# A change to a kernel

A Trainium2 kernel in Tile for eight cores. Each change is traced through the code before it is run; then its result is given, and at the end why.

## The inputs

From the reference program:

~~~python
kernel_name = 'mk_recurrent_d1_jaxref_r8_c731ec'
~~~

The reference program's inputs, by name, type and shape, before any split over the cores:

~~~text
L0_attn_inputs: bfloat16 [32, 256, 128]
L0_attn_Wq: bfloat16 [128, 64]
L0_attn_Wk: bfloat16 [128, 64]
L0_attn_Wg1: bfloat16 [128, 16]
L0_attn_Wg2: bfloat16 [16, 64]
L0_attn_Wv: bfloat16 [128, 128]
L0_attn_Wg: bfloat16 [128, 128]
L0_attn_bg: bfloat16 [128]
L0_attn_Wo: bfloat16 [128, 128]
L0_ffn_router_w: bfloat16 [8, 128]
L0_ffn_w1: bfloat16 [8, 128, 256]
L0_ffn_w2: bfloat16 [8, 256, 128]
~~~

## The kernel

This version passes the check below.

~~~python
import numpy as np
import ml_dtypes
from concourse import mybir, bass
from concourse.libnrt import PhysicalAddress
from concourse.replica_groups import logical_to_physical_core_id, get_dma_mask_from_physical
BF = mybir.dt.bfloat16
F32 = mybir.dt.float32
F16 = mybir.dt.float16
U32 = mybir.dt.uint32
I32 = mybir.dt.int32
A = mybir.AluOpType
AF = mybir.ActivationFunctionType
X = mybir.AxisListType.X
NE = 8
LN_EPS = 1e-5
GN_EPS = 1e-5
def input_shard_spec():
    return {"L0_attn_inputs": (("core_a", "core_b", "hbm"), None, None)}
def _constants():
    ident = np.eye(128, dtype=np.float32)
    rep = np.zeros((4, 4, 4, 4, 4, 4, 8), np.float32)
    for k in range(4):
        for h in range(4):
            for c in range(4):
                rep[k, h, c, c, k, h, :] = 1.0
    rep = np.tile(rep.reshape(64, 512), (2, 1))
    selc = np.zeros((4, 4, 8, 4, 4, 4, 8), np.float32)
    for h in range(4):
        for c in range(4):
            selc[:, h, :, c, h, c, :] = np.eye(8, dtype=np.float32) - 0.125
    hsum = np.repeat(np.eye(16, dtype=np.float32), 8, axis=0)
    hrep = np.zeros((8, 16, 4, 16, 8), np.float32)
    for j in range(4):
        for h in range(16):
            hrep[j, h, j, h, :] = 1.0
    ctr = np.eye(128, dtype=np.float32) - 1.0 / 128
    rep = np.stack([rep * (np.arange(128) // 64 == s)[:, None] for s in range(2)], 1).reshape(128, 1024)
    rest = np.concatenate([ctr, selc.reshape(128, 512), hsum, hrep.reshape(128, 512)], axis=1).astype(ml_dtypes.bfloat16)
    full = np.concatenate([rep.astype(np.float16).view(np.uint16), rest.view(np.uint16)], axis=1)
    return ident.astype(ml_dtypes.bfloat16), full.view(ml_dtypes.bfloat16)
ORDER = """
ms0:POOL st0:DVE xTt1:PE pv0:POOL st1:DVE ln0:ACT rw1:PE xTc1:ACT xTt0:PE wuB:PE nb0:DVE ln1:ACT xnb0:DVE
xna0:POOL xTc0:ACT nb1:DVE rw2:DVE xna1:DVE rw3:PE xnb1:ACT pq:POOL xnTt0:PE rw4:DVE pz:POOL wg1:PE pv:POOL
wuC:PE xnTc0:ACT wg2:DVE xnTt1:PE pk1:POOL wg3:PE q0m:PE pk0:POOL xnTc1:ACT wg4:DVE v0m:PE ms1:POOL q0c:DVE
v0c:ACT qk1m:PE kg0:PE qk1c:ACT v1m:PE d0s:DMA ab0:DVE v1c:ACT kg1:PE lg:PE ab1:DVE pv1:POOL e10:ACT d1s:DMA
kvm1:PE e11:ACT r1:DVE r2:DVE l10:ACT kvm0:PE l11:ACT vc1:ACT gl0:DVE r3:POOL vc0:ACT gl1:DVE coll:POOL
gh0:ACT dk0:DMA kv00:DVE r4:ACT gm00:PE dv0:DMA gh1:ACT r5a:DVE H04:PE kv01:DVE dv1:DMA tab1:ACT r5b:POOL
gm01:PE sc00:DVE dk1:DMA r6:PE H01:PE G04:ACT gm03:PE r7:DVE sc01:DVE dwd:DMA gm02:PE H06:PE G01:ACT dq0:DMA
kv03:POOL kv02:DVE dq1:DMA H15:PE G06:ACT sc02:DVE H02:PE G15:ACT sc03:DVE gm12:PE H13:PE G02:ACT H11:PE
G13:ACT kv12:DVE kv10:POOL dwb00:DMA kv13:DVE gm10:PE dwb01:DMA sc12:DVE H14:PE G11:ACT kv11:POOL dwb11:DMA
gm13:PE dwb10:DMA H00:PE G14:ACT qs02:DVE qs01:DVE qs00:POOL qs03:DVE H05:PE G00:ACT sc13:DVE qs12:POOL O0:PE
G05:ACT sc10:DVE H12:PE sq0:ACT gm11:PE W01:POOL W00:DVE G12:ACT H03:PE sc11:DVE V0:PE Y00:PE G03:ACT H07:PE
qs10:DVE oe0:ACT W02:POOL qs13:DVE Y01:PE G07:ACT qs11:DVE H17:PE W04:DVE O1:PE W05:DVE G17:ACT n10:DVE
W07:POOL W03:DVE H10:PE sq1:ACT H16:PE n20:DVE G10:ACT W06:DVE V1:PE Y04:PE n40:DVE oe1:DVE G16:ACT Y05:PE
W17a:POOL n11:DVE n50:DVE n21:DVE Z1:PE n60:DVE n41:DVE Y07:PE tab2:ACT n80:DVE n51:DVE W14a:DVE W15a:POOL
Z0:PE W10:DVE Y06:PE Bt0:PE zs0:ACT Y02:PE W12:POOL Bc0:DVE n61:DVE zs1:ACT B0:PE gr0:DVE Y03:PE n81:DVE
og0:DVE Bt1:PE ye0:ACT W14b:DVE sp0:PE Bc1:DVE W11:POOL Y10:PE W13:DVE si0:ACT se0:ACT B1:PE gr1:DVE Y14a:PE
Y17a:PE sg0:DVE Y13:PE fin0:DVE W16b:DVE Y15a:PE send0:POOL W15b:DVE Y12:PE W17b:POOL W16a:DVE Y11:PE og1:DVE
Y16a:PE sp1:PE si1a:ACT Y16b:PE sg1a:DVE Y14b:PE Y17b:PE fin1a:DVE Y15b:PE send1a:POOL si1b:ACT sg1b:DVE
fin1b:DVE send1:POOL
""".split()
def kernel(tc, ins, outs):
    nc = tc.nc
    out = outs[0] if isinstance(outs, (list, tuple)) else outs
    w = {k.replace("L0_attn_", "").replace("L0_ffn_", "f_"): v for k, v in ins.items()}
    c_id, c_rest = _constants()
    idram = nc.inline_tensor(c_id, name="ident")
    cdram = nc.inline_tensor(c_rest, name="consts")
    PE, V, S_, G, D = nc.tensor, nc.vector, nc.scalar, nc.gpsimd, nc.sync
    ENG = {"DVE": V, "POOL": G}
    with (
        tc.sbuf_pool(name="sb", bufs=1) as sb,
        tc.sbuf_pool(name="wk", bufs=2) as wk,
        tc.psum_pool(name="ps", bufs=1) as ps,
        tc.tile_pool(name="dr", bufs=1, space=bass.MemoryType.DRAM) as dr,
        tc.manual_schedule(),
    ):
        P = {}
        def bank(key, dt=F32, shape=(128, 512), tag="m", bufs=3):
            P[key] = ps.tile(list(shape), dt, name=tag, tag=tag, bufs=bufs)
            return P[key]
        def T(name, shape, dt=BF):
            return sb.tile(list(shape), dt, name=name)
        tord = lambda ap: ap.rearrange("q (p j) -> q j p", j=4)
        nat = lambda ap: ap.rearrange("q (j p) -> q j p", j=4)
        b8 = lambda ap: ap.unsqueeze(2).to_broadcast([128, 8, 8])
        flat = lambda t: t.rearrange("p c t -> p (c t)")
        flat3 = lambda t: t.rearrange("d a b c -> d (a b c)")
        rows = lambda a: a.rearrange("(r c) t -> r (c t)", c=4)
        recv = [T(f"recv{i}", (128, 8, 512)) for i in range(2)]
        fin = [T(f"fin{i}", (128, 4, 128)) for i in range(2)]
        xt = T("xt", (128, 2, 4, 128))
        ident = T("ident", (128, 128))
        cst = T("cst", (128, 1152))
        hst = T("hst", (128, 1040))
        nT = [T(f"nT{u}", (64, 128)) for u in range(2)]
        rep = cst[:, 0:1024].bitcast(F16).rearrange("p (s c q) -> p s c q", s=2, c=4)
        ctr = cst[:, 1024:1152]
        sel = hst[:, 0:512].rearrange("p (c q) -> p c q", c=4)
        hsum = hst[:, 512:528]
        hrep = hst[0:64, 528:1040].rearrange("p (j q) -> p j q", j=4)
        wkk = T("wkk", (128, 64))
        wv = T("wv", (128, 128))
        wq = T("wq", (128, 64))
        wg1 = T("wg1", (128, 16))
        wg2 = T("wg2", (16, 64))
        rw = T("rw", (8, 128))
        w1s = T("w1s", (128, NE, 256))
        w2s = T("w2s", (128, NE, 2, 128))
        wg = T("wg", (128, 128))
        bg = T("bg", (128, 1))
        bgf = T("bgf", (128, 1), F32)
        wo = T("wo", (128, 128))
        warm = T("warm", (128, 512))
        wkr = T("wkr", (128, 2, 4, 4, 8))
        wvr = T("wvr", (128, 2, 4, 4, 8))
        wqkp = T("wqkp", (128, 2, 64))
        wvp = T("wvp", (128, 128))
        st = T("st", (128, 8, 6), F32)
        mv = T("mv", (128, 8, 2), F32)
        rstd = T("rstd", (128, 8), F32)
        nb = T("nb", (128, 8), F32)
        lnv = T("lnv", (128, 8), F32)
        xn = T("xn", (128, 2, 4, 128))
        xT = T("xT", (128, 2, 512))
        xnT = T("xnT", (128, 2, 512))
        rwT = T("rwT", (128, 8))
        rT = T("rT", (128, 2, 8))
        wg1T = T("wg1T", (16, 128))
        w12 = T("w12", (128, 64))
        ab = [T(f"ab{u}", (128, 256), F32) for u in range(2)]
        gl = [T(f"gl{u}", (128, 256), F32) for u in range(2)]
        gh = [T(f"gh{u}", (128, 256), F16) for u in range(2)]
        ls = T("ls", (128, 8, 8), F32)
        mx = T("mx", (128, 8, 8), F32)
        le = T("le", (128, 8, 8), F32)
        ge = T("ge", (128, 8, 8), F32)
        dd = T("dd", (128, 8), F32)
        wr = T("wr", (128, 2, 8, 4))
        wT = T("wT", (64, 128))
        wb = T("wb", (128, 2, 8, 512))
        vr = [T(f"vr{u}", (128, 4, 512)) for u in range(2)]
        kr = [T(f"kr{u}", (128, 4, 512)) for u in range(2)]
        qr = [T(f"qr{u}", (128, 4, 512)) for u in range(2)]
        qkv = T("qkv", (128, 4, 512))
        S = [T(f"S{u}", (128, 4, 512)) for u in range(2)]
        hb = {}
        sq = [T(f"sq{u}", (128, 4, 128)) for u in range(2)]
        gz = [T(f"gz{u}", (128, 4, 128)) for u in range(2)]
        gr = [T(f"gr{u}", (128, 4, 128)) for u in range(2)]
        ob = [T(f"ob{u}", (128, 4, 128)) for u in range(2)]
        se = T("se", (128, 4, 128))
        ogT = [T(f"ogT{u}", (128, 4, 128)) for u in range(2)]
        nv = [T(f"nv{u}", (128, 4, 16), F32) for u in range(2)]
        nr = [T(f"nr{u}", (128, 4, 16), F32) for u in range(2)]
        na = [T(f"na{u}", (128, 4, 16), F32) for u in range(2)]
        npp = [T(f"np{u}", (128, 4, 16), F32) for u in range(2)]
        nrb = [T(f"nrb{u}", (128, 4, 16)) for u in range(2)]
        ye = T("ye", (128, 4, 128), F32)
        g2 = [T(f"g2{u}", (128, 4, 128)) for u in range(2)]
        sg = [T(f"sg{u}", (128, 4, 128)) for u in range(2)]
        dq = [dr.tile([2, 128, 512], BF, name=f"dq{u}") for u in range(2)]
        wd = dr.tile([64, 128], BF, name="wd")
        xs = w["inputs"].rearrange("(u s) l d -> u (s l) d", u=2)
        for u in range(2):
            D.dma_start(out=xt[:, u], in_=xs[u].rearrange("(p j) d -> p j d", j=4))
        S_.dma_start(out=ident[:], in_=idram[:, :])
        S_.preload_act_table_set("natural_log_exp_and_others")
        G.dma_start(out=wv[:], in_=w["Wv"][:, :])
        G.dma_start(out=wkk[:], in_=w["Wk"][:, :])
        D.dma_start(out=rw[:], in_=w["f_router_w"][:, :])
        D.dma_start(out=wg1[:], in_=w["Wg1"][:, :])
        D.dma_start(out=wg2[:], in_=w["Wg2"][:, :])
        D.dma_start(out=cst[:], in_=cdram[:, 0:1152])
        D.dma_start(out=wq[:], in_=w["Wq"][:, :])
        D.dma_start(out=w1s[:], in_=w["f_w1"].rearrange("e d f -> d e f"))
        D.dma_start(out=wg[:], in_=w["Wg"][:, :])
        D.dma_start(out=bg[:], in_=w["bg"][:].unsqueeze(1))
        D.dma_start(out=wo[:], in_=w["Wo"][:, :])
        D.dma_start(out=w2s[:], in_=w["f_w2"].rearrange("e (p i) d -> p e i d", i=2))
        D.dma_start(out=hst[:], in_=cdram[:, 1152:2192])
        V.memset(warm[:], 0.0)
        wp = [ps.tile([128, 2, 512], F32, name=f"wp{i}", tag="h", bufs=2) for i in range(1)]
        X_ = {}
        def warm_up(n):
            for _ in range(n):
                PE.matmul(wp[0][:, 0], warm[:, 0:128], warm[:], start=True, stop=True)
        warm_up(6)
        X_["wuB"] = lambda e: warm_up(2)
        X_["wuC"] = lambda e: warm_up(2)
        def step(*names):
            def deco(f):
                for n in names:
                    X_[n] = f
                return f
            return deco
        def transposes(key, src):
            tp = bank(key, BF, (128, 4, 128))
            for j in range(4):
                PE.transpose(tp[:, j], src[:, j], ident[:])
        def evac(e, dst, src, scale=1.0):
            if e == "ACT":
                S_.activation(dst, src, AF.Copy, scale=scale)
            elif scale == 1.0:
                V.tensor_copy(dst, src)
            else:
                V.tensor_scalar(dst, src, scale, None, A.mult)
        k4 = wkk[:].rearrange("d (h c k) -> d c k h", h=4, c=4)
        v4 = wv[:].rearrange("d (h c v) -> d c h v", h=4, c=4)
        for c in range(2):
            X_[f"pk{c}"] = lambda e, c=c: G.tensor_copy(wkr[:, c], k4[:, c].unsqueeze(3).to_broadcast([128, 4, 4, 8]))
            X_[f"pv{c}"] = lambda e, c=c: G.tensor_copy(wvr[:, c], v4[:, c].unsqueeze(1).to_broadcast([128, 4, 4, 8]))
        @step("pq")
        def _(e):
            for i, t in enumerate((wq, wkk)):
                G.tensor_copy(wqkp[:, i].rearrange("d (k s) -> d k s", k=4), t[:].rearrange("d (s k) -> d k s", k=4))
        X_["pz"] = lambda e: G.tensor_copy(bgf[:], bg[:])
        @step("pv")
        def _(e):
            for h in range(4):
                G.tensor_copy(wvp[:, h * 32:h * 32 + 32].rearrange("d (v c) -> d v c", c=4), wv[:, h * 32:h * 32 + 32].rearrange("d (c v) -> d v c", c=4))
        for u in range(2):
            X_[f"xTt{u}"] = lambda e, u=u: transposes(f"xT{u}", xt[:, u])
            X_[f"xTc{u}"] = lambda e, u=u: evac(e, xT[:, u].rearrange("p (j t) -> p j t", j=4), P[f"xT{u}"][:])
            X_[f"xnTt{u}"] = lambda e, u=u: transposes(f"xnT{u}", xn[:, u])
            X_[f"xnTc{u}"] = lambda e, u=u: evac(e, xnT[:, u].rearrange("p (j t) -> p j t", j=4), P[f"xnT{u}"][:])
            def f_st(e, u=u):
                for j in range(4):
                    V.bn_stats(st[:, u * 4 + j], xt[:, u, j])
                for j in range(4):
                    V.bn_aggr(mv[:, u * 4 + j], st[:, u * 4 + j])
            X_[f"st{u}"] = f_st
            def f_ln(e, u=u):
                s4 = slice(u * 4, u * 4 + 4)
                S_.activation(lnv[:, s4], mv[:, s4, 1], AF.Ln, bias=LN_EPS)
                S_.activation(rstd[:, s4], lnv[:, s4], AF.Exp, scale=-0.5)
            X_[f"ln{u}"] = f_ln
            def f_nb(e, u=u):
                s4 = slice(u * 4, u * 4 + 4)
                V.scalar_tensor_tensor(nb[:, s4], mv[:, s4, 0], -1.0, rstd[:, s4], A.mult, A.mult)
            X_[f"nb{u}"] = f_nb
            for h, js in (("a", (0, 1)), ("b", (2, 3))):
                def f_xn(e, u=u, js=js):
                    for j in js:
                        k = u * 4 + j
                        if e == "ACT":
                            S_.activation(xn[:, u, j], xt[:, u, j], AF.Identity, bias=nb[:, k:k + 1], scale=rstd[:, k:k + 1])
                        else:
                            ENG[e].tensor_scalar(xn[:, u, j], xt[:, u, j], rstd[:, k:k + 1], nb[:, k:k + 1], A.mult, A.add)
                X_[f"xn{h}{u}"] = f_xn
            def f_kg(e, u=u):
                kg = bank(f"kg{u}", F32, (128, 256))
                xsq = xnT[:, u].rearrange("d (j s p) -> d s j p", j=4, s=2)
                for s in range(2):
                    PE.matmul(kg[s * 64:(s + 1) * 64], w12[:], xsq[:, s], start=True, stop=True)
            X_[f"kg{u}"] = f_kg
            def f_ab(e, u=u):
                if e == "ACT":
                    S_.activation(ab[u][:], P[f"kg{u}"][:], AF.Abs)
                else:
                    V.tensor_scalar(ab[u][:].bitcast(U32), P[f"kg{u}"][:].bitcast(U32), 0x7FFFFFFF, None, A.bitwise_and)
            X_[f"ab{u}"] = f_ab
            X_[f"e1{u}"] = lambda e, u=u: S_.activation(ab[u][:], ab[u][:], AF.Exp, scale=-1.0)
            X_[f"l1{u}"] = lambda e, u=u: S_.activation(ab[u][:], ab[u][:], AF.Ln, bias=1.0)
            def f_gl(e, u=u):
                V.scalar_tensor_tensor(tord(gl[u][:]), nat(P[f"kg{u}"][:]), 0.0, nat(ab[u][:]), A.min, A.subtract)
                V.memset(gl[u][:, 0:1], -1e6)
            X_[f"gl{u}"] = f_gl
            X_[f"gh{u}"] = lambda e, u=u: S_.activation(gh[u][:], gl[u][:], AF.Exp, scale=1.0 / 16)
        X_["rw1"] = lambda e: PE.transpose(bank("rw1", BF, (128, 8))[:], rw[:], ident[0:8, 0:8])
        X_["rw2"] = lambda e: V.tensor_copy(rwT[:], P["rw1"][:])
        X_["rw3"] = lambda e: PE.matmul(bank("rw3", F32, (128, 8))[:], ctr, rwT[:], start=True, stop=True)
        @step("rw4")
        def _(e):
            V.tensor_copy(rT[:, 0], P["rw3"][:])
            V.tensor_tensor(rT[:, 1], P["rw3"][:], rT[:, 0], A.subtract)
        X_["wg1"] = lambda e: PE.transpose(bank("wg1", BF, (16, 128))[:], wg1[:], ident[:])
        X_["wg2"] = lambda e: V.tensor_copy(wg1T[:], P["wg1"][:])
        X_["wg3"] = lambda e: PE.matmul(bank("wg3", F32, (128, 64))[:], wg1T[:], wg2[:], start=True, stop=True)
        X_["wg4"] = lambda e: V.tensor_copy(w12[:].rearrange("d (k s) -> d k s", k=4), P["wg3"][:].rearrange("d (s k) -> d k s", k=4))
        @step("lg")
        def _(e):
            lg = bank("lg", F32, (128, 8, 8), "y", 1)
            for u in range(2):
                for j in range(4):
                    for i in range(2):
                        PE.matmul(lg[:, u * 4 + j], xT[:, u, j * 128:(j + 1) * 128], rT[:, i], start=(u == 0 and j == 0 and i == 0), stop=(i == 1), skip_group_check=True)
        X_["r1"] = lambda e: V.tensor_tensor(ls[:], P["lg"][:], b8(rstd[:]), A.mult)
        @step("r2")
        def _(e):
            for k in range(8):
                V.max(mx[:, k], ls[:, k])
            V.tensor_tensor(ge[:], ls[:], b8(mx[:, :, 1]), A.is_ge)
        @step("r3")
        def _(e):
            ENG[e].tensor_tensor(dd[:], mx[:, :, 1], mx[:, :, 0], A.subtract)
            ENG[e].tensor_tensor(le[:], ls[:], b8(mx[:, :, 0]), A.subtract)
        @step("r4")
        def _(e):
            S_.activation(dd[:], dd[:], AF.Exp)
            S_.activation(le[:], le[:], AF.Exp)
        @step("r5a")
        def _(e):
            V.tensor_scalar(dd[:], dd[:], 1.0, None, A.add)
            V.reciprocal(dd[:], dd[:])
        @step("r5b")
        def _(e):
            ENG[e].tensor_tensor(ge[:], ge[:], le[:], A.mult)
            ENG[e].tensor_tensor(wr[:].rearrange("p u e j -> p u j e"), ge[:].rearrange("p (u j) e -> p u j e", u=2),
                                 b8(dd[:]).rearrange("p (u j) e -> p u j e", u=2), A.mult)
        X_["r6"] = lambda e: PE.transpose(bank("r6", BF, (64, 128))[:], wr[:].rearrange("p u e j -> p (u e j)"), ident[:])
        X_["r7"] = lambda e: V.tensor_copy(wT[:], P["r6"][:])
        X_["dwd"] = lambda e: D.dma_start(out=wd[:], in_=wT[:])
        for u in range(2):
            for i in range(2):
                X_[f"dwb{u}{i}"] = lambda e, u=u, i=i: D.dma_start(out=wb[:, u, i * 4:i * 4 + 4].rearrange("p e t -> p (e t)"),
                                                                  in_=wd[u * 32 + i * 16:u * 32 + i * 16 + 16].rearrange("r p -> (r p)").partition_broadcast(128))
        for c in range(4):
            def f_kvm(e, c=c):
                p = bank(f"kv{c}", F32, (128, 2, 512), "h", 2)
                PE.matmul(p[:, 1], flat3(wvr[:, c]), xnT[:, 0], start=True, stop=True)
                PE.matmul(p[:, 0], flat3(wkr[:, c]), xnT[:, 0], start=True, stop=True)
            X_[f"kvm{c}"] = f_kvm
            X_[f"vc{c}"] = lambda e, c=c: S_.activation(vr[0][:, c], P[f"kv{c}"][:, 1], AF.Copy, scale=0.5)
            X_[f"kv0{c}"] = lambda e, c=c: V.tensor_tensor(tord(kr[0][:, c]), nat(P[f"kv{c}"][:, 0]), nat(vr[0][:, c]), A.mult)
            for u in range(2):
                if u == 1 or c > 1:
                    X_[f"kv{u}{c}"] = lambda e, u=u, c=c: ENG[e].tensor_tensor(kr[u][:, c], kr[u][:, c], vr[u][:, c], A.mult)
        for u in range(2):
            cs = slice((2, 0)[u], 4)
            ts = slice(cs.start * 512, 2048)
            X_[f"q0m" if u == 0 else "qk1m"] = lambda e, u=u: PE.matmul(bank(f"qk{u}")[:], wqkp[:].rearrange("d i f -> d (i f)"), xnT[:, u], start=True, stop=True)
            X_[f"q0c" if u == 0 else "qk1c"] = lambda e, u=u: evac(e, tord(qkv[:, 2 * u]), nat(P[f"qk{u}"][:]))
            X_[f"v{u}m"] = lambda e, u=u: PE.matmul(bank(f"v{u}")[:], wvp[:], xnT[:, u], start=True, stop=True)
            X_[f"v{u}c"] = lambda e, u=u: evac(e, tord(qkv[:, 2 * u + 1]), nat(P[f"v{u}"][:]), 0.5)
            X_[f"d{u}s"] = lambda e, u=u: D.dma_start(out=dq[u][:].rearrange("i p t -> p i t"), in_=qkv[:, 2 * u:2 * u + 2])
            X_[f"dk{u}"] = lambda e, u=u, cs=cs, ts=ts: D.dma_start(out=flat(kr[u][:, cs]), in_=rows(dq[u][0, 64:128])[:, ts].unsqueeze(1).to_broadcast([16, 8, ts.stop - ts.start]))
            X_[f"dv{u}"] = lambda e, u=u, cs=cs, ts=ts: D.dma_start(out=flat(vr[u][:, cs]), in_=rows(dq[u][1])[:, ts].unsqueeze(0).to_broadcast([4, 32, ts.stop - ts.start]))
            X_[f"dq{u}"] = lambda e, u=u: D.dma_start(out=flat(qr[u][:]), in_=rows(dq[u][0, 0:64]).unsqueeze(1).to_broadcast([16, 8, 2048]))
        X_["tab1"] = lambda e: S_.preload_act_table_set("gelu_and_others")
        X_["tab2"] = lambda e: S_.preload_act_table_set("silu_and_others")
        for u in range(2):
            for c in range(4):
                def f_gm(e, u=u, c=c):
                    gp = bank(f"g{u}{c}")
                    for s in range(2):
                        PE.matmul(gp[:, s * 256:(s + 1) * 256], rep[:, s, c], gh[u][:], start=(s == 0), stop=True, skip_group_check=True)
                X_[f"gm{u}{c}"] = f_gm
                X_[f"sc{u}{c}"] = lambda e, u=u, c=c: V.tensor_tensor_scan(S[u][:, c], P[f"g{u}{c}"][:], kr[u][:, c], 0.0, A.mult, A.add)
                X_[f"qs{u}{c}"] = lambda e, u=u, c=c: ENG[e].tensor_tensor(S[u][:, c], S[u][:, c], qr[u][:, c], A.mult)
            for x in range(NE):
                def f_H(e, u=u, x=x):
                    hp = bank(f"h{u}{x}", F32, (128, 2, 512), "h", 2)
                    for i in range(2):
                        PE.matmul(hp[:, i], w1s[:, x, i::2], xnT[:, u], start=True, stop=True)
                X_[f"H{u}{x}"] = f_H
                def f_G(e, u=u, x=x):
                    hb[u, x] = T(f"hb{u}{x}", (128, 2, 512))
                    S_.activation(hb[u, x][:], P[f"h{u}{x}"][:], AF.Gelu)
                X_[f"G{u}{x}"] = f_G
                parts = {"": (0, 4)} if u == 0 or x < 4 else {"a": (0, 2), "b": (2, 4)}
                for h, (j0, j1) in parts.items():
                    t = slice(j0 * 128, j1 * 128)
                    X_[f"W{u}{x}{h}"] = lambda e, u=u, x=x, t=t: ENG[e].tensor_tensor(
                        hb[u, x][:, :, t], hb[u, x][:, :, t], wb[:, u, x, t].unsqueeze(1).to_broadcast([128, 2, t.stop - t.start]), A.mult)
                    def f_Y(e, u=u, x=x, js=range(j0, j1)):
                        if x == 0:
                            bank(f"y{u}", F32, (128, 4, 128), "y", 1)
                        for i in range(2):
                            for j in js:
                                PE.matmul(P[f"y{u}"][:, j], hb[u, x][:, i, j * 128:(j + 1) * 128], w2s[:, x, i], start=(x == 0 and i == 0 and j == 0), stop=(i == 1), skip_group_check=True)
                    X_[f"Y{u}{x}{h}"] = f_Y
            def f_O(e, u=u):
                op = bank(f"o{u}", F32, (128, 4, 128))
                for c in range(4):
                    PE.matmul(op[:], sel[:, c], tord(S[u][:, c]), start=(c == 0), stop=(c == 3))
            X_[f"O{u}"] = f_O
            X_[f"sq{u}"] = lambda e, u=u: S_.activation(sq[u][:], P[f"o{u}"][:], AF.Square)
            X_[f"oe{u}"] = lambda e, u=u: evac(e, ob[u][:], P[f"o{u}"][:], 0.375 * 8 ** 0.5)
            X_[f"Z{u}"] = lambda e, u=u: PE.matmul(bank(f"z{u}")[:], wg[:], xnT[:, u], start=True, stop=True)
            X_[f"zs{u}"] = lambda e, u=u: S_.activation(gz[u][:], nat(P[f"z{u}"][:]), AF.Silu, bias=bgf[:, 0:1])
            X_[f"gr{u}"] = lambda e, u=u: ENG[e].tensor_tensor(gr[u][:], ob[u][:], gz[u][:], A.mult)
            def f_V(e, u=u):
                vp = bank(f"v{u}_", F32, (128, 4, 16))
                for j in range(4):
                    PE.matmul(vp[:, j], sq[u][:, j], hsum, start=(j == 0), stop=True, skip_group_check=True)
            X_[f"V{u}"] = f_V
            I = lambda t: t[:].bitcast(I32)
            X_[f"n1{u}"] = lambda e, u=u: V.tensor_scalar(nv[u][:], P[f"v{u}_"][:], 8 * GN_EPS, None, A.add)
            X_[f"n2{u}"] = lambda e, u=u: V.tensor_scalar(I(nr[u]), I(nv[u]), -0.5, float(0x5F3759DF), A.mult, A.add)
            X_[f"n4{u}"] = lambda e, u=u: ENG[e].tensor_tensor(na[u][:], nr[u][:], nr[u][:], A.mult)
            X_[f"n5{u}"] = lambda e, u=u: ENG[e].tensor_tensor(na[u][:], na[u][:], nv[u][:], A.mult)
            X_[f"n6{u}"] = lambda e, u=u: V.scalar_tensor_tensor(npp[u][:], na[u][:], -10.0 / 3, na[u][:], A.add, A.mult)
            X_[f"n8{u}"] = lambda e, u=u: V.scalar_tensor_tensor(nrb[u][:], npp[u][:], 5.0, nr[u][:], A.add, A.mult)
            X_[f"Bt{u}"] = lambda e, u=u: PE.transpose(bank(f"bt{u}", BF, (64, 128))[:], nrb[u][:].rearrange("p j h -> p (j h)"), ident[:])
            X_[f"Bc{u}"] = lambda e, u=u: evac(e, nT[u][:], P[f"bt{u}"][:])
            def f_B(e, u=u):
                bp = bank(f"b{u}", F32, (128, 4, 128))
                for j in range(4):
                    PE.matmul(bp[:, j], hrep[:, j], nT[u][:], start=(j == 0), stop=True, skip_group_check=True)
            X_[f"B{u}"] = f_B
            X_[f"og{u}"] = lambda e, u=u: V.tensor_tensor(ogT[u][:], gr[u][:], P[f"b{u}"][:], A.mult)
            def f_sp(e, u=u):
                sp = bank(f"sp{u}", F32, (128, 4, 128))
                for j in range(4):
                    PE.matmul(sp[:, j], ogT[u][:, j], wo[:], start=(j == 0), stop=True, skip_group_check=True)
            X_[f"sp{u}"] = f_sp
        X_["ye0"] = lambda e: S_.copy(ye[:], P["y0"][:])
        X_["si0"] = lambda e: S_.activation(g2[0][:], ye[:], AF.Silu)
        X_["se0"] = lambda e: S_.copy(se[:], P["sp0"][:])
        X_["sg0"] = lambda e: ENG[e].tensor_tensor(sg[0][:], se[:], g2[0][:], A.mult)
        X_["fin0"] = lambda e: ENG[e].tensor_tensor(fin[0][:], sg[0][:], xt[:, 0], A.add)
        for i, x in enumerate("ab"):
            js = slice(2 * i, 2 * i + 2)
            X_[f"si1{x}"] = lambda e, js=js: S_.activation(g2[1][:, js], P["y1"][:, js], AF.Silu)
            X_[f"sg1{x}"] = lambda e, js=js: V.tensor_tensor(sg[1][:, js], P["sp1"][:, js], g2[1][:, js], A.mult)
            X_[f"fin1{x}"] = lambda e, js=js: V.tensor_tensor(fin[1][:, js], sg[1][:, js], xt[:, 1, js], A.add)
        X_["ms0"] = lambda e: ENG[e].memset(recv[0][:].bitcast(U32), 0)
        X_["ms1"] = lambda e: ENG[e].memset(recv[1][:].bitcast(U32), 0)
        orr = out.rearrange("(r u s) l d -> u r (s l d)", r=8, u=2)
        cc = None
        def send(n, u, js):
            src = fin[u][:, js].rearrange("p j d -> p (j d)")
            cols = slice(js.start * 128, js.stop * 128)
            for arm in tc.SwitchCoreId([mybir.EngineType.Pool, mybir.EngineType.SP]):
                rank = arm.logical % 8
                root = arm.logical - rank
                dphys = logical_to_physical_core_id(root, arm.node_id_4)
                if rank == 0:
                    if n == 0:
                        cc.wait_entry_barrier(synchronizes=[r[:] for r in recv])
                    tot = 0
                    for s in range(1, 8):
                        sphys = logical_to_physical_core_id(root + s, arm.node_id_4)
                        tot += bin(get_dma_mask_from_physical(sphys, dphys)).count("1")
                    cc.wait_inc(cc.sems[n], tot, acquire=[recv[u][:, :, cols]])
                    D.dma_start(out=orr[u][0].rearrange("(p f) -> p f", p=128)[:, cols], in_=src)
                    D.dma_start(out=orr[u][1:8].rearrange("r (p f) -> p r f", p=128)[:, :, cols], in_=recv[u][:, 1:8, cols])
                else:
                    pa = PhysicalAddress.from_phys(dphys, node_id=arm.node_id_4)
                    cc.remote_dma(recv[u][:, rank, cols], src, remote_sem=cc.sems[n], pid=pa.pnc, routing_id=pa.rid,
                                  dma_engine_mask=get_dma_mask_from_physical(int(arm) % 128, dphys))
        X_["send0"] = lambda e: send(0, 0, slice(0, 4))
        X_["send1a"] = lambda e: send(1, 1, slice(0, 2))
        X_["send1"] = lambda e: send(2, 1, slice(2, 4))
        names = [s.split(":") for s in ORDER]
        cut = [n for n, _ in names].index("coll")
        for n, e in names[:cut]:
            X_[n](e)
        with tc.collective(replica_groups=[list(range(8))], shared_outs=[r[:] for r in recv], sems=3) as cc:
            for n, e in names[cut + 1:]:
                X_[n](e)
~~~

## The check

Each version is built for the chip and then run in the instruction-level simulator with its race detector on. The run must end, and the outputs must be finite and agree with the reference within bounds. A version can fail by a data race, a semaphore race, a deadlock, NaN or inf, wrong values, a read of memory that it has not written, or a refusal by the build. The simulator fills memory that was never written with NaN and refuses most reads of bytes that still belong to an earlier tile. Tile gives a tile its slot at its first write; tiles of one tag take their slots in the order in which the code first writes them, while other ready work may be reordered; a deadlock over slots is found when the kernel is built.

## Change 1, to the kernel above

~~~diff
--- before.py
+++ after.py
@@ -38,26 +38,25 @@
     rest = np.concatenate([ctr, selc.reshape(128, 512), hsum, hrep.reshape(128, 512)], axis=1).astype(ml_dtypes.bfloat16)
     full = np.concatenate([rep.astype(np.float16).view(np.uint16), rest.view(np.uint16)], axis=1)
     return ident.astype(ml_dtypes.bfloat16), full.view(ml_dtypes.bfloat16)
-ORDER = """
-ms0:POOL st0:DVE xTt1:PE pv0:POOL st1:DVE ln0:ACT rw1:PE xTc1:ACT xTt0:PE wuB:PE nb0:DVE ln1:ACT xnb0:DVE
-xna0:POOL xTc0:ACT nb1:DVE rw2:DVE xna1:DVE rw3:PE xnb1:ACT pq:POOL xnTt0:PE rw4:DVE pz:POOL wg1:PE pv:POOL
-wuC:PE xnTc0:ACT wg2:DVE xnTt1:PE pk1:POOL wg3:PE q0m:PE pk0:POOL xnTc1:ACT wg4:DVE v0m:PE ms1:POOL q0c:DVE
-v0c:ACT qk1m:PE kg0:PE qk1c:ACT v1m:PE d0s:DMA ab0:DVE v1c:ACT kg1:PE lg:PE ab1:DVE pv1:POOL e10:ACT d1s:DMA
-kvm1:PE e11:ACT r1:DVE r2:DVE l10:ACT kvm0:PE l11:ACT vc1:ACT gl0:DVE r3:POOL vc0:ACT gl1:DVE coll:POOL
-gh0:ACT dk0:DMA kv00:DVE r4:ACT gm00:PE dv0:DMA gh1:ACT r5a:DVE H04:PE kv01:DVE dv1:DMA tab1:ACT r5b:POOL
-gm01:PE sc00:DVE dk1:DMA r6:PE H01:PE G04:ACT gm03:PE r7:DVE sc01:DVE dwd:DMA gm02:PE H06:PE G01:ACT dq0:DMA
-kv03:POOL kv02:DVE dq1:DMA H15:PE G06:ACT sc02:DVE H02:PE G15:ACT sc03:DVE gm12:PE H13:PE G02:ACT H11:PE
-G13:ACT kv12:DVE kv10:POOL dwb00:DMA kv13:DVE gm10:PE dwb01:DMA sc12:DVE H14:PE G11:ACT kv11:POOL dwb11:DMA
-gm13:PE dwb10:DMA H00:PE G14:ACT qs02:DVE qs01:DVE qs00:POOL qs03:DVE H05:PE G00:ACT sc13:DVE qs12:POOL O0:PE
-G05:ACT sc10:DVE H12:PE sq0:ACT gm11:PE W01:POOL W00:DVE G12:ACT H03:PE sc11:DVE V0:PE Y00:PE G03:ACT H07:PE
-qs10:DVE oe0:ACT W02:POOL qs13:DVE Y01:PE G07:ACT qs11:DVE H17:PE W04:DVE O1:PE W05:DVE G17:ACT n10:DVE
-W07:POOL W03:DVE H10:PE sq1:ACT H16:PE n20:DVE G10:ACT W06:DVE V1:PE Y04:PE n40:DVE oe1:DVE G16:ACT Y05:PE
-W17a:POOL n11:DVE n50:DVE n21:DVE Z1:PE n60:DVE n41:DVE Y07:PE tab2:ACT n80:DVE n51:DVE W14a:DVE W15a:POOL
-Z0:PE W10:DVE Y06:PE Bt0:PE zs0:ACT Y02:PE W12:POOL Bc0:DVE n61:DVE zs1:ACT B0:PE gr0:DVE Y03:PE n81:DVE
-og0:DVE Bt1:PE ye0:ACT W14b:DVE sp0:PE Bc1:DVE W11:POOL Y10:PE W13:DVE si0:ACT se0:ACT B1:PE gr1:DVE Y14a:PE
-Y17a:PE sg0:DVE Y13:PE fin0:DVE W16b:DVE Y15a:PE send0:POOL W15b:DVE Y12:PE W17b:POOL W16a:DVE Y11:PE og1:DVE
-Y16a:PE sp1:PE si1a:ACT Y16b:PE sg1a:DVE Y14b:PE Y17b:PE fin1a:DVE Y15b:PE send1a:POOL si1b:ACT sg1b:DVE
-fin1b:DVE send1:POOL
+ORDER = """ms1:POOL st0:DVE xTt1:PE pv1:POOL st1:DVE ln0:ACT pk0:POOL xTt0:PE pv:POOL xTc1:ACT rw1:PE wuB:PE nb0:DVE
+rw2:DVE ln1:ACT xna0:DVE xnb0:POOL xTc0:ACT nb1:DVE rw3:PE wg1:PE rw4:DVE xnb1:ACT wg2:DVE xnTt0:PE xna1:DVE
+pz:POOL pq:POOL lg:PE xnTc0:ACT pv0:POOL pk1:POOL wg3:PE wuC:PE r1:DVE ms0:POOL wg4:DVE r2:DVE xnTt1:PE v0m:PE
+xnTc1:ACT q0m:PE v0c:DVE q0c:ACT qk1m:PE r3:DVE kg0:PE qk1c:ACT kg1:PE d0s:DMA coll:POOL ab0:DVE r4:ACT v1m:PE
+ab1:DVE e10:ACT kvm0:PE v1c:DVE e11:ACT kvm1:PE l10:ACT r5a:DVE d1s:DMA l11:ACT r5b:POOL gl0:DVE vc0:ACT
+gl1:DVE vc1:ACT r6:PE kv00:DVE gh0:ACT dk0:DMA gh1:ACT r7:DVE gm01:PE kv01:DVE dv0:DMA H13:PE tab1:ACT dwd:DMA
+gm00:PE sc01:DVE gm11:PE dv1:DMA H17:PE G13:ACT dk1:DMA gm03:PE sc00:DVE H01:PE G17:ACT H14:PE G01:ACT
+kv03:DVE dwb00:DMA kv02:DVE gm02:PE dq0:DMA sc03:DVE H00:PE G14:ACT dq1:DMA dwb01:DMA H15:PE G00:ACT sc02:DVE
+dwb10:DMA gm10:PE dwb11:DMA H02:PE G15:ACT gm12:PE kv10:DVE kv11:POOL H10:PE G02:ACT kv12:DVE sc10:DVE
+kv13:POOL H03:PE G10:ACT gm13:PE sc12:DVE G03:ACT H05:PE W02:POOL Z0:PE W00:DVE G05:ACT H06:PE sc13:DVE Y00:PE
+G06:ACT H04:PE qs01:POOL qs00:DVE Y02:PE G04:ACT qs03:DVE sc11:DVE H16:PE qs02:POOL H12:PE G16:ACT qs12:DVE
+W01:POOL O0:PE qs10:DVE G12:ACT qs11:DVE qs13:DVE H07:PE W06:DVE sq0:ACT H11:PE G07:ACT W04:DVE W03:POOL V0:PE
+Y01:PE n10:DVE oe0:ACT n20:DVE O1:PE W05:DVE G11:ACT W10:DVE Y05:PE n40:DVE sq1:ACT W07:DVE Y03:PE n50:POOL
+tab2:ACT W15a:POOL W11:DVE V1:PE Y04:PE n60:DVE n11:DVE Y07:PE n80:DVE W13:POOL W14a:DVE zs0:ACT Bt0:PE
+n21:DVE Y06:PE Bc0:DVE n41:DVE gr0:DVE B0:PE ye0:ACT n51:DVE Z1:PE og0:DVE oe1:ACT Y10:PE W15b:POOL n61:DVE
+si0:ACT sp0:PE n81:DVE W17a:DVE Y11:PE se0:ACT W16a:DVE Bt1:PE W14b:POOL zs1:ACT Y13:PE sg0:DVE Bc1:DVE
+Y17a:PE fin0:DVE send0:POOL Y14a:PE gr1:DVE W17b:POOL B1:PE W12:DVE Y16a:PE Y15a:PE og1:DVE Y12:PE W16b:DVE
+sp1:PE si1a:ACT Y15b:PE sg1a:DVE Y14b:PE Y16b:PE fin1a:DVE Y17b:PE send1a:POOL si1b:ACT sg1b:DVE fin1b:DVE
+send1:POOL
 """.split()
 def kernel(tc, ins, outs):
     nc = tc.nc
~~~

### Trace

1. The diff has one hunk, the ORDER string.
   - It permutes names and changes some engine suffixes. No tile, shape or step body changes.
   - It affects PSUM tags `m` (3 slots of one bank), `h` (2 slots of two banks) and `y` (1 slot), which total 3+4+1 = 8 banks. It also affects the place of `coll`, the activation-table preloads, and the engines of `xna0`, `xnb0`, `r3`, `v0c`, `q0c`, `v1c`, `kv03`, `kv10`, `kv13`, `n50`, `oe1` and several `W` steps.

2. Is every old name still present once? The families were counted.
   - All eight `gm`, `sc` and `qs` are there. H appears as 13,17,01,14,00,15,02,10,03,05,06,04,16,12,07,11, sixteen in all, and G has the same sixteen.
   - W and Y each have 8 names for u=0, plus 10 to 13 and both halves of 14 to 17.
   - All `dwb`, `dk`, `dv`, `dq`, `ms`, `pk`, `pv`, `pz`, `pq`, `wuB`, `wuC`, both `tab` and three sends are present. Nothing is lost.

3. Does any early read come before its writer?
   - `xna0:DVE xnb0:POOL` follow `ln0` and `nb0`. `xnb1` and `xna1` follow `nb1`. `xnTt0` follows both halves of u=0, and `xnTt1` both halves of u=1.
   - `lg` moved forward. It reads `xT` (`xTc1`, `xTc0` earlier) and `rT` (`rw4` earlier).
   - `r1` reads all of `rstd`, complete after `ln1`.
   - `v0m` needs `wvp` (`pv` earlier), `q0m` needs `wqkp` (`pq` earlier), and `kg0` needs `w12` (`wg4` earlier).
   - `kvm0` needs `pv0`, `pk0`; `kvm1` needs `pv1`, `pk1`; all four are earlier. These reads close.

4. Tag `m`, first stretch: can a fourth tile be demanded while three are live in program order?
   - xT1, xT0; `xTc1` frees one; rw1; `rw2` and `xTc0` free both. rw3, wg1; `rw4`, `wg2` free. xnT0, `xnTc0`. wg3, `wg4`.
   - xnT1, v0; `xnTc1`; q0; `v0c`, `q0c`. qk1, kg0; `qk1c`; kg1; v1. Live are kg0, kg1, v1, which is three.
   - `v1c`, `gl0`, `gl1` all precede `r6`, so it starts from an empty tag.

5. Tag `m`, middle.
   - g01, g00; `sc01`; g11, g03 gives g00,g11,g03 = 3. `sc00`; g02 gives g11,g03,g02 = 3.
   - `sc03`, `sc02`; g10, g12 gives 3 with g11. `sc10`; g13 gives g11,g12,g13. `sc12`; z0 gives g11,g13,z0 = 3.
   - `sc13` and `sc11` come before `O0`. g11 is held long, yet its reader `sc11` depends only on `kv11` and `gm11`, both earlier.

6. Tag `m`, end.
   - z0,o0; `V0` makes 3. `n10` and `oe0` (with `sq0` earlier) precede `O1`: z0,o1. `V1` makes 3.
   - `n11` and `zs0` precede `Bt0`: o1,bt0. `Bc0`; b0; z1 gives o1,b0,z1 = 3.
   - `og0`, `oe1` precede `sp0`. `se0` precedes `Bt1`; `Bc1`, `zs1` precede `B1`; `og1` precedes `sp1`. The count never reaches four, so no slot cycle arises here.

7. Tags `h` and `y`.
   - The warm-up tile's last write is `wuC`, before `kvm0`. kv0 and kv1 end at `kv00` and `kv01`, both before `H13`.
   - H13,H17; `G13`; H01; `G17`; H14; `G01`; H00; `G14`; H15; `G00`; H02; `G15`; H10; `G02`; H03; `G10`,`G03`; H05; `G05`; H06; `G06`; H04; `G04`; H16,H12; `G16`,`G12`; H07,H11. The count is never above two.
   - `y`: lg ends at `r1`, long before `Y00`. All eight of Y00,02,01,05,03,04,07,06 precede `ye0`, which precedes `Y10`. No deadlock is left.

8. Does the accumulation start stay first? `start=(x == 0 and i == 0 and j == 0)` sits in `Y00` and `Y10`, and each is the first Y of its tile. The Trainium skill's PSUM page says that a first matmul clears the bits of the whole bank, so later ones overwrite once and then add. For u=1, `Y10 Y11 Y13 Y17a Y14a Y16a Y15a Y12` all precede `si1a`, and Y15b, Y14b, Y16b, Y17b precede `si1b`. Both halves are complete when read.

9. Middle dependencies.
   - `kv03`, `kv02` follow `dk0`, `dv0`. kv10, kv11, kv12, kv13 follow `dk1`, `dv1` and precede their `sc`.
   - Each `qs` follows its `sc` and `dq0` or `dq1`. `O0` follows qs01,00,03,02; `O1` follows qs12,10,11,13.
   - `d0s` follows `q0c`, `v0c`; `d1s` follows `qk1c`, `v1c`.
   - `r6` follows `r5b`; `dwd` follows `r7`; `dwb00` precedes `W02`, `dwb01` precedes `W06`, and `dwb10`, `dwb11` precede `W10` and `W15a`. Each Y follows its own W, for example W17b before Y17b.

10. Are the moved operands legal?
    - POOL gets `n50` (na, nv: SBUF fp32), `kv13` (kr, vr) and `xnb0` (xt, rstd, nb). None is PSUM, which the skill's GPSIMD page forbids.
    - `v0c` and `v1c` on DVE take `V.tensor_scalar` from PSUM into bf16 SBUF. `q0c` and `oe1` on ACT take Copy with a scale from PSUM into SBUF. Both branches exist in `evac`.
    - `r3:DVE` reads mx and ls, both SBUF. `ENG` holds only DVE and POOL, and no step reaches `ENG[e]` with ACT.

11. Activation tables: Exp and Ln work (`e1`, `l1`, `r4`, `gh1`) precedes `tab1`. The last Gelu, `G11`, and `sq1` precede `tab2`. Silu steps `zs0`, `si0`, `zs1`, `si1a`, `si1b` follow it. `oe1` now runs after `tab2` as Copy, a cheap function that the skill's ScalarE page says is in every set.

12. Collective: `ms1` is first and `ms0` comes before `coll`, so both `recv` buffers are zeroed before entry. More work (`ab0`, `kvm0`, `d1s`) lies inside, touching only local tiles. `send0` follows `fin0`, `send1a` follows `fin1a`, `send1` follows `fin1b`. Semaphores 0, 1, 2 keep their columns and counts. Rank 0 waits for peers whose sends depend on no later step of rank 0, so POOL's later `W17b` is only delayed.

13. Remaining chains: n1,n2,n4,n5,n6,n8 are in order for both u; `gr0` follows `zs0` and `oe0`, `gr1` follows `zs1` and `oe1`. `sg0` follows `se0` and `si0`. Cross-engine pairs inside these, such as DVE `n40` to POOL `n50`, are tracked tile accesses that receive semaphores.

14. No fault was met. The riskiest new access is the long hold of g11 and then z0 in tag `m`, with three live at `Z0`; `sc13` and `sc11` before `O0` close it. The forecast is a pass.

Verdict before the run: it passes the check (chance of passing: 94 in 100).

### Result

The version passed the check.

## Why change 1 passed

A near version deadlocked:

~~~text
concourse.bass_interp.DeadlockException: Deadlock detected!
Tile h_351 (needed by I-352, InstMatmult from kernel.py::321) is waiting for a slot of tag 'h' (without tag= or offset=, a tile's tag is its name) of pool 'ps' (bufs=2); all of that tag's slots are held by h_336, wp0_216.
If the tiles on a line above must be live at the same time, raise bufs= for their tag or give some of them another tag.
Core 0, ins I-353, InstMatmult from kernel.py::322 deadlocked waiting for instruction I-352, InstMatmult from kernel.py::321 to start in instruction I-353
[cut]
~~~

From that version to this one:

~~~diff
--- before.py
+++ after.py
@@ -39,24 +39,23 @@
     full = np.concatenate([rep.astype(np.float16).view(np.uint16), rest.view(np.uint16)], axis=1)
     return ident.astype(ml_dtypes.bfloat16), full.view(ml_dtypes.bfloat16)
-ORDER = """
-ms0:POOL st0:DVE pv:POOL xTt1:PE st1:DVE ln0:ACT pk1:POOL rw1:PE xTc1:ACT xTt0:PE pv0:POOL rw2:DVE nb0:DVE
-ln1:ACT rw3:PE wuB:PE xna0:POOL rw4:DVE nb1:DVE xnb0:DVE xnb1:ACT pk0:POOL wg1:PE xna1:DVE xnTt0:PE pv1:POOL
-pq:POOL wg2:DVE xTc0:ACT xnTc0:DVE xnTt1:PE ms1:POOL wg3:PE xnTc1:ACT lg:PE v1m:PE r1:DVE wg4:DVE qk1m:PE
-v1c:ACT kg1:PE qk1c:DVE pz:POOL kg0:PE ab1:ACT kvm0:PE ab0:ACT r2:DVE d1s:DMA e11:ACT kvm1:PE e10:ACT l11:ACT
-r3:POOL wuC:PE l10:ACT gl1:DVE vc1:ACT q0m:PE gl0:DVE v0m:PE r4:ACT gh1:ACT r5a:DVE kv01:DVE gh0:ACT r5b:POOL
-vc0:ACT gm00:PE q0c:DVE dk1:DMA coll:POOL H15:PE tab1:ACT dv1:DMA kv00:DVE r6:PE H07:PE v0c:DVE G15:ACT
-gm12:PE r7:DVE sc00:DVE d0s:DMA gm10:PE dwd:DMA H00:PE G07:ACT dq1:DMA gm01:PE H12:PE G00:ACT sc01:DVE H13:PE
-G12:ACT H02:PE G13:ACT kv12:DVE kv13:POOL gm13:PE kv11:DVE H06:PE G02:ACT sc12:DVE dk0:DMA kv10:POOL dv0:DMA
-H17:PE G06:ACT sc13:DVE dq0:DMA gm11:PE dwb00:DMA H11:PE G17:ACT qs12:POOL dwb01:DMA sc10:DVE dwb11:DMA H01:PE
-G11:ACT qs13:POOL dwb10:DMA gm02:PE sc11:DVE H14:PE G01:ACT qs10:POOL gm03:PE H04:PE G14:ACT kv03:DVE kv02:DVE
-qs11:DVE H05:PE G04:ACT sc02:DVE qs01:POOL O1:PE G05:ACT sc03:DVE qs02:POOL H03:PE sq1:ACT H10:PE G03:ACT
-qs00:DVE W00:POOL V1:PE Z0:PE qs03:DVE n11:DVE O0:PE G10:ACT W05:DVE W06:DVE H16:PE sq0:ACT W01:POOL W04:DVE
-oe1:ACT Y00:PE G16:ACT W03:DVE V0:PE Y05:PE n10:DVE n21:DVE Y03:PE oe0:ACT n20:DVE n41:DVE n40:DVE W07:DVE
-tab2:ACT Y06:PE n50:POOL n51:POOL n60:DVE Y04:PE W16a:POOL W02:DVE Y01:PE n80:DVE W10:DVE zs0:ACT Bt0:PE
-W11:POOL Y07:PE Bc0:DVE n61:DVE gr0:DVE B0:PE n81:DVE Y02:PE og0:DVE Bt1:PE Z1:PE ye0:ACT W13:DVE sp0:PE
-W15b:POOL Y10:PE si0:ACT Bc1:DVE W15a:DVE B1:PE W12:DVE se0:ACT Y11:PE W17a:POOL zs1:ACT sg0:DVE Y13:PE
-fin0:DVE Y15a:PE gr1:DVE send0:POOL Y17a:PE W14a:DVE Y16a:PE W14b:POOL og1:DVE Y12:PE W17b:DVE Y14a:PE
-W16b:DVE sp1:PE si1a:ACT Y14b:PE sg1a:DVE Y17b:PE Y16b:PE fin1a:DVE Y15b:PE send1a:POOL si1b:ACT sg1b:DVE
-fin1b:DVE send1:POOL
+ORDER = """ms1:POOL st0:DVE xTt1:PE pv1:POOL st1:DVE ln0:ACT pk0:POOL xTt0:PE pv:POOL xTc1:ACT rw1:PE wuB:PE nb0:DVE
+rw2:DVE ln1:ACT xna0:DVE xnb0:POOL xTc0:ACT nb1:DVE rw3:PE wg1:PE rw4:DVE xnb1:ACT wg2:DVE xnTt0:PE xna1:DVE
+pz:POOL pq:POOL lg:PE xnTc0:ACT pv0:POOL pk1:POOL wg3:PE wuC:PE r1:DVE ms0:POOL wg4:DVE r2:DVE xnTt1:PE v0m:PE
+xnTc1:ACT q0m:PE v0c:DVE q0c:ACT qk1m:PE r3:DVE kg0:PE qk1c:ACT kg1:PE d0s:DMA coll:POOL ab0:DVE r4:ACT v1m:PE
+ab1:DVE e10:ACT kvm0:PE v1c:DVE e11:ACT kvm1:PE l10:ACT r5a:DVE d1s:DMA l11:ACT r5b:POOL gl0:DVE vc0:ACT
+gl1:DVE vc1:ACT r6:PE kv00:DVE gh0:ACT dk0:DMA gh1:ACT r7:DVE gm01:PE kv01:DVE dv0:DMA H13:PE tab1:ACT dwd:DMA
+gm00:PE sc01:DVE gm11:PE dv1:DMA H17:PE G13:ACT dk1:DMA gm03:PE sc00:DVE H01:PE G17:ACT H14:PE G01:ACT
+kv03:DVE dwb00:DMA kv02:DVE gm02:PE dq0:DMA sc03:DVE H00:PE G14:ACT dq1:DMA dwb01:DMA H15:PE G00:ACT sc02:DVE
+dwb10:DMA gm10:PE dwb11:DMA H02:PE G15:ACT gm12:PE kv10:DVE kv11:POOL H10:PE G02:ACT kv12:DVE sc10:DVE
+kv13:POOL H03:PE G10:ACT gm13:PE sc12:DVE G03:ACT H05:PE W02:POOL Z0:PE W00:DVE G05:ACT H06:PE sc13:DVE Y00:PE
+G06:ACT H04:PE qs01:POOL qs00:DVE Y02:PE G04:ACT qs03:DVE sc11:DVE H16:PE qs02:POOL H12:PE G16:ACT qs12:DVE
+W01:POOL O0:PE qs10:DVE G12:ACT qs11:DVE qs13:DVE H07:PE W06:DVE sq0:ACT H11:PE G07:ACT W04:DVE W03:POOL V0:PE
+Y01:PE n10:DVE oe0:ACT n20:DVE O1:PE W05:DVE G11:ACT W10:DVE Y05:PE n40:DVE sq1:ACT W07:DVE Y03:PE n50:POOL
+tab2:ACT W15a:POOL W11:DVE V1:PE Y04:PE n60:DVE n11:DVE Y07:PE n80:DVE W13:POOL W14a:DVE zs0:ACT Bt0:PE
+n21:DVE Y06:PE Bc0:DVE n41:DVE gr0:DVE B0:PE ye0:ACT n51:DVE Z1:PE og0:DVE oe1:ACT Y10:PE W15b:POOL n61:DVE
+si0:ACT sp0:PE n81:DVE W17a:DVE Y11:PE se0:ACT W16a:DVE Bt1:PE W14b:POOL zs1:ACT Y13:PE sg0:DVE Bc1:DVE
+Y17a:PE fin0:DVE send0:POOL Y14a:PE gr1:DVE W17b:POOL B1:PE W12:DVE Y16a:PE Y15a:PE og1:DVE Y12:PE W16b:DVE
+sp1:PE si1a:ACT Y15b:PE sg1a:DVE Y14b:PE Y16b:PE fin1a:DVE Y17b:PE send1a:POOL si1b:ACT sg1b:DVE fin1b:DVE
+send1:POOL
 """.split()
 def kernel(tc, ins, outs):
~~~

The place most easily broken is tag `h` of pool `ps`: two slots, shared by the warm-up tile `wp`, the two `kv` tiles that `ORDER` makes (`kvm0` and `kvm1`) and the sixteen `H` tiles. `warm_up` writes `wp[0]`, and its last writer in program order is `wuC`. `ORDER` fixes when that tile can be released.

In this version `wuC:PE` stands before `xnTt1`, and `kvm0:PE`, `kvm1:PE` come later. `wp` can therefore be freed before the first `kv` tile. `kv0` and `kv1` then hold the two slots, and `kv00` with `vc0`, and `kv01` with `vc1`, read them before or beside the first `H` matmuls without needing a PE step that stands after the first `H`.

In the near version the order is `kvm0:PE ab0:ACT r2:DVE d1s:DMA e11:ACT kvm1:PE ... wuC:PE`. `kvm0` takes the second slot while `wp` still holds the first, and `kvm1` asks for a third. The message fits: slots of `h` held by `h_336` (`kv0`) and `wp0_216`, with `h_351` (`kv1`) waiting; the matmuls on the adjacent lines 321 and 322 are the two of `f_kvm`. PE issues in the given order, so `wuC`, the last user of `wp`, sits behind the blocked `kvm1`. `kv0` is not released either: its reader `vc0:ACT` stands after `vc1:ACT`, which reads what `kvm1` writes, and `kv00` needs the result of `vc0`. That the slot rule counts live tiles comes from the message: "all of that tag's slots are held".

The trace in hindsight. The forecast was right. Step 7 decided it: it places `wuC` before `kvm0`, which is exactly what the near version breaks.

Step 7 also says of the `H` tiles "The count is never above two". Recounted from the new `ORDER`: H13, H17; `G13`, H01; `G17`, H14; `G01`, H00; onward to H07, `G07` after H11; two at most, so it holds. Steps 4 to 6 recount to at most three in tag `m`.

Step 12's last clause gives a wrong reason: `cc.wait_inc` only declares the coming count and holds no engine, so it does not itself delay POOL's `W17b`; rank 0's later reads of the `recv` columns in `acquire=`, the output DMA on SP, wait for the peers' sends. Steps 1 and 10 also leave out that `qs00`, `qs01`, `qs02` and `qs12` change engine; their operands are all in SBUF, so this is legal. The pass settles the doubts over tags `m`, `h` and `y`, and over early reads, in the checker only; nothing was run on a chip.

To carry over. When an order string of a manually scheduled kernel is permuted, list for each PSUM tag the first and last user of every tile, warm-up tiles included, and check that the live count never exceeds `bufs` when an engine reaches the next first write.
